# A change to a kernel

A Trainium2 kernel in Tile. Each change is traced through the code before it is run; then its result is given, and at the end why.

## The inputs

From the reference program:

~~~python
kernel_name = 'mk_gps_d2_gnn_r16_1d46fa'
~~~

The reference program's inputs, by name, type and shape:

~~~text
x: float32 [3125, 256]
src: int32 [100000]
dst: int32 [100000]
L0_gnn_W_ae: float32 [256, 512]
L0_gnn_b_ae: float32 [512]
L0_gnn_W1: float32 [512, 512]
L0_gnn_b1: float32 [512]
L0_gnn_W2: float32 [512, 256]
L0_gnn_b2: float32 [256]
L0_mix_Wq: float32 [256, 256]
L0_mix_Wkv: float32 [512, 256]
L0_mix_Wproj: float32 [256, 256]
L0_mix_bproj: float32 [256]
L0_ffn_W_gat: float32 [256, 16]
L0_ffn_att_src: float32 [4, 4]
L0_ffn_att_dst: float32 [4, 4]
L0_ffn_b_gat: float32 [16]
L0_ffn_ln_gamma: float32 [16]
L0_ffn_ln_beta: float32 [16]
L0_ffn_W1: float32 [4, 256, 512]
L0_ffn_b1: float32 [4, 512]
L0_ffn_W2: float32 [4, 512, 256]
L0_ffn_b2: float32 [4, 256]
L0_ffn_edge_index: int32 [2, 65536]
L1_gnn_W1: float32 [256, 256]
L1_gnn_W2: float32 [256, 256]
L1_mix_Wqkv: float32 [768, 256]
L1_mix_bqkv: float32 [768]
L1_mix_Wproj: float32 [256, 256]
L1_mix_bproj: float32 [256]
L1_mix_temperature: float32 [1, 8, 1, 1]
L1_ffn_Wr: float32 [256, 8]
L1_ffn_br: float32 [8]
L1_ffn_W1: float32 [8, 256, 256]
L1_ffn_b1: float32 [8, 256]
L1_ffn_g1: float32 [8, 256]
L1_ffn_be1: float32 [8, 256]
L1_ffn_m1: float32 [8, 256]
L1_ffn_v1: float32 [8, 256]
L1_ffn_W2: float32 [8, 256, 256]
L1_ffn_b2: float32 [8, 256]
L1_ffn_g2: float32 [8, 256]
L1_ffn_be2: float32 [8, 256]
L1_ffn_m2: float32 [8, 256]
L1_ffn_v2: float32 [8, 256]
L1_ffn_Wo: float32 [8, 256, 256]
L1_ffn_bo: float32 [8, 256]
~~~

## The kernel

This version passes the check below. Parts that the changes do not touch are left out, as marked.

~~~python
from contextlib import ExitStack
import concourse.bass as bass
import concourse.tile as tile
from concourse import mybir
from concourse._compat import with_exitstack
F32 = mybir.dt.float32
F32R = mybir.dt.float32r
BF16 = mybir.dt.bfloat16
F16 = mybir.dt.float16
I32 = mybir.dt.int32
AF = mybir.ActivationFunctionType
OP = mybir.AluOpType
AX = mybir.AxisListType
PSUM = bass.MemoryType.PSUM
DRAM = bass.MemoryType.DRAM
P = 128
N = 3125
C = 256
NT = 25
LAST = N - (NT - 1) * P
NPAD = NT * P
PITCH = NPAD
DUMP = NPAD * PITCH
QUAD = 4
PAIR = 2
FLAT1 = DUMP + QUAD * P
# ... lines 27 to 31 left out
BLK = 8
# ... lines 33 to 35 left out
def _room(e, n):
    import math
    out = []
    for d in range(0, n, BLK):
        m = e * (math.sqrt(min(d + BLK, n) / n) - math.sqrt(d / n))
        out.append(math.ceil((m + 4.5 * math.sqrt(m * (1 - m / e))) / P))
    return out
ROOM = _room(E0, N)
# ... lines 44 to 47 left out
HEADS, HD = 8, 32
# ... lines 49 to 54 left out
CH = [list(range(t, t + 4)) for t in range(0, 20, 4)] + [[20, 21], [22, 23, 24]]
# ... lines 56 to 63 left out
N_ROWS = _n
# ... lines 65 to 82 left out
def tile_gps_layers(ctx: ExitStack, tc: tile.TileContext, a: dict, out: bass.AP):
    nc = tc.nc
    PE, DVE, ACT, POOL = nc.tensor, nc.vector, nc.scalar, nc.gpsimd
    def pool(name, bufs=1, **kw):
# ... lines 87 to 90 left out
    def load_x():
# ... lines 92 to 97 left out
        nc.scalar.dma_start(x[:LAST, NT - 1, :], a["x"][(NT - 1) * P:N, :])
    rows = keep.tile([P, N_ROWS], F32, name="rows")
    cols = keep.tile([P, N_COLS], F32, name="cols")
    def load_consts():
        nc.scalar.dma_start(rows, a["rows"][:, :N_ROWS].to_broadcast([P, N_ROWS]))
        nc.scalar.dma_start(cols, a["cols"])
    def row_d(name):
        at, w = ROW_AT[name]
        return a["rows"][:, at:at + w]
    def row(name):
        at, w = ROW_AT[name]
        return rows[:, at:at + w]
    def col(name):
        at, w = COL_AT[name]
# ... lines 112 to 114 left out
    ident = keep.tile([P, P], F32, name="ident")
    DVE.tensor_scalar(ident, steps, 0.0, None, op0=OP.is_equal)
# ... lines 117 to 119 left out
    def load_w(p, name, k, rows=slice(None), **kw):
        w = a[name][rows]
# ... lines 122 to 151 left out
    def to_columns(ps, tag, xn, ts, dst):
        w = len(ts) * P
        for k in range(2):
            p = ps.tile([P, 512], F32, name="tr", tag=tag)
            for i in range(len(ts)):
                PE.transpose(p[:, i * P:(i + 1) * P], xn[:, i, k * P:(k + 1) * P], ident)
# ... lines 158 to 172 left out
    def columns_split(ps, tag, xn, ts, dst):
        w = len(ts) * P
        for k in range(2):
            p = ps.tile([P, 512], F32, name="tr", tag=tag)
            for i in range(len(ts)):
                PE.transpose(p[:, i * P:(i + 1) * P], xn[:, i, k * P:(k + 1) * P], ident)
            split(ACT, DVE, dst[0][:, k, :w], dst[1][:, k, :w], p[:, :w])
    def put(ts):
# ... lines 181 to 186 left out
        if full < n:
            nc.sync.dma_start(out[(NT - 1) * P:N, :], x[:LAST, NT - 1, :])
    def row_of(ps, tag, dst, src, w=P):
        n = len(src)
        p = ps.tile([P, 512], F32, name="rb", tag=tag)
        for i, s in enumerate(src):
            PE.transpose(p[:, i * P:(i + 1) * P], s.to_broadcast([P, P]), ident)
# ... lines 194 to 201 left out
    edge_w = edges.enter_context(pool("edge_w", bufs=3))
# ... lines 203 to 208 left out
    qT_d = dram.tile([2, P, NPAD], F32, name="qT_d")
# ... lines 210 to 219 left out
    def clear1():
        for q in range(2):
            flat = cnt1[q][0:DUMP, :].rearrange("(r p k c) o -> r p k (c o)", p=P, k=4, c=800)
            for r in range(flat.shape[0]):
                nc.sync.dma_start(flat[r], zero[:, None, :].to_broadcast([P, 4, 800]))
                yield
            nc.sync.dma_start(cnt1[q][DUMP:FLAT1, :].rearrange("(p c) o -> p (c o)", p=P), zero[:, :QUAD])
# ... lines 227 to 236 left out
    with pool("pre") as pp, pool("pre_w", bufs=2) as pw, pool("ps_pre", space=PSUM) as ps:
# ... lines 238 to 258 left out
        upto = pp.tile([112, NPAD], F32, name="upto")
        with nc.allow_low_precision("whole numbers below 4096"):
            POOL.iota(upto, pattern=[[1, NPAD]], base=0, channel_multiplier=0,
# ... lines 262 to 268 left out
        DVE.tensor_copy(ident16, ident)
# ... lines 270 to 283 left out
        for t in range(7):
            below = pw.tile([112, NPAD], F32R, name="below")
# ... lines 286 to 293 left out
        for b in range(7):
# ... lines 295 to 297 left out
            for i in range(n):
                c = 4 * b + i
                junk = pw.tile([P, P], BF16, name="junk")
                DVE.scalar_tensor_tensor(
                    junk[:, :P - 1], got[b][:, i, :P - 1], own[:, c:c + 1], ones[:, :P - 1],
# ... lines 303 to 308 left out
        nc.sync.dma_start(begin_d[0:NPAD, :].rearrange("(t p) o -> p (t o)", p=P), count[:, :NT])
        rest = begin_d.shape[0] - NPAD
        nc.sync.dma_start(begin_d[NPAD:, :].rearrange("(p c) o -> p (c o)", c=8), ends[:rest // 8, :])
# ... lines 312 to 321 left out
        DVE.scalar_tensor_tensor(place, place, float(NT), hi, op0=OP.mult, op1=OP.add)
# ... lines 323 to 326 left out
        DVE.tensor_copy(quad[:, :, :, 0, :], lo[:, :, :, None].to_broadcast([112, 7, P, 2]))
        DVE.tensor_copy(quad[:, :, :, 1, :], place[:, :, :, None].to_broadcast([112, 7, P, 2]))
# ... lines 329 to 354 left out
        DVE.tensor_scalar(bad[:112, 2:3], least[:, 2:3], float(N - 1), None, op0=OP.is_gt)
# ... lines 356 to 360 left out
        DVE.scalar_tensor_tensor(bad[:, 5:6], own[:, NT - 1:], float(N), bad[:, 5:6], op0=OP.is_ge, op1=OP.mult)
# ... lines 362 to 377 left out
    ps_key = edges.enter_context(pool("ps_key", space=PSUM))
    ps_cell = edges.enter_context(pool("ps_cell", space=PSUM))
    def blocks(p):
        wide = BLK * NT
        def rows_like(out_, values, first, r, w):
            DVE.tensor_tensor(
                out_.rearrange("p r (j q) -> p r j q", q=2),
                values[:, :, None, :].to_broadcast([P, r, w // 2, 2]),
                upto16[:, first:first + w].rearrange("p (j q) -> p j q", q=2)[:, None].to_broadcast([P, r, w // 2, 2]),
                op=OP.is_equal,
            )
        units, held = [], 0
        for j, r in enumerate(ROOM):
            if not units or held + r > 8:
                units.append([])
                held = 0
            units[-1].append(j)
            held += r
        for unit in units:
            many = sum(ROOM[j] for j in unit)
            e = p.tile([P, max(8, max(ROOM)), 4], F16, name="e", bufs=6)
            first = 0
            for j in unit:
                r = ROOM[j]
                at = nc.values_load(
                    begin[j // SLOTS[1]:j // SLOTS[1] + 1, j % SLOTS[1]:j % SLOTS[1] + 1],
                    engines=(mybir.EngineType.SP,), min_val=0, max_val=E0,
                    skip_runtime_bounds_check_because="a count of the edges",
                )
                nc.sync.dma_start(e[:, first:first + r, :], ed[bass.ds(at, P * r), :].rearrange("(p r) c -> p r c", p=P))
                first += r
            first, one = 0, None
            for j in unit:
                r = ROOM[j]
                acc = ps_cell.tile([P, 512], F32, name="cells")
                for i0 in range(0, r, 8):
                    n = min(8, r - i0)
                    if i0 or j == unit[0]:
                        m = n if r > 8 else many
                        one = p.tile([P, 8, P], F16, name="one", bufs=3)
                        rows_like(one[:, :m, :], e[:, first + i0:first + i0 + m, 0:2], 0, m, P)
                        base = first + i0
                    place = p.tile([P, 8, wide], F16, name="place", bufs=2)
                    rows_like(place[:, :n, :], e[:, first + i0:first + i0 + n, 2:4], j * BLK % TURN * NT, n, wide)
                    for i in range(n):
                        PE.matmul(acc[:, :wide], one[:, first + i0 + i - base, :], place[:, i, :],
                                  start=i0 + i == 0, stop=False, skip_group_check=True)
                first += r
                d0, d1 = j * BLK, min(N, (j + 1) * BLK)
                while d0 < d1:
                    t, n = d0 // P, min(d1, (d0 // P + 1) * P) - d0
                    at = (d0 - j * BLK) * NT + t
                    PE.matmul(
                        acc[:, at:at + (n - 1) * NT + 1:NT], ident16, ident16[:, d0 % P:d0 % P + n],
                        start=False, stop=True, skip_group_check=True,
                    )
                    d0 += n
                q = j % GROUP
                if q == 0:
                    stage = p.tile([P, NT, GROUP * BLK], F16, name="stage")
                ACT.copy(
                    stage[:, :, q * BLK:(q + 1) * BLK].rearrange("p k d -> p d k"),
                    acc[:, :wide].rearrange("p (d k) -> p d k", k=NT),
                )
                if q == GROUP - 1 or j == len(ROOM) - 1:
                    t = (j - q) * BLK // P
                    c = next(c for c, ts in enumerate(CH) if t in ts)
                    c0 = (t - CH[c][0]) * P
                    nc.gpsimd.dma_start(cnt0[c][:, :, c0:c0 + (q + 1) * BLK], stage[:, :, :(q + 1) * BLK])
                yield
    def keys1(p, key):
        ei = p.tile([P, 2, COLS1], I32, name="ei")
        nc.scalar.dma_start(ei, a["edge_index"].rearrange("s (p c) -> p s c", p=P))
        DVE.tensor_scalar(key, ei[:, 0, :], float(N - 1), float(PITCH), op0=OP.min, op1=OP.mult)
        DVE.scalar_tensor_tensor(key, ei[:, 1, :], float(N), key, op0=OP.min, op1=OP.add)
    def orders(p):
        order = p.tile([P, 2 * PAIR - 1, P], BF16, name="order")
        DVE.memset(order[:, :PAIR - 1, :], SEEN)
        DVE.memset(order[:, PAIR:, :], 1.0)
        DVE.tensor_scalar(order[:, PAIR - 1, :], steps, 0.0, SEEN, op0=OP.is_lt, op1=OP.mult)
        DVE.tensor_scalar(order[:, PAIR - 1, :], order[:, PAIR - 1, :], 1.0, None, op0=OP.max)
        return order
    def dumps(p, base, pitch):
        dump = p.tile([P, QUAD], F32, name="dump")
        POOL.iota(dump, pattern=[[1, QUAD]], base=base, channel_multiplier=pitch, allow_small_or_imprecise_dtypes=True)
# ... lines 463 to 480 stand in the diff
            idx = p.tile([P, QUAD], I32, name="idx")
            DVE.tensor_add(idx, cell, dump)
            add = p.tile([P, QUAD], mats[0].dtype, name="add" + str(mats[0].dtype))
            DVE.scalar_tensor_tensor(add, val, SEEN, val, op0=OP.is_lt, op1=OP.mult)
            for g0 in range(0, QUAD, PAIR):
                b = (c0 + g0) // PAIR % len(mats)
                now = []
                for g in range(g0, g0 + PAIR):
                    o = nc.gpsimd.indirect_dma_start(
                        out=mats[b], out_offset=bass.IndirectOffsetOnAxis(ap=idx[:, g:g + 1], axis=0),
                        in_=add[:, g:g + 1], in_offset=None, compute_op=OP.add,
                    )
                    for q in now:
                        tc.declare_no_dep(o.ins, q.ins, reason="the cells of a batch are distinct")
                    after(o, last[b])
                    now.append(o)
                last[b] = now
            yield
    def after(ins, others):
        for o in others:
            tc.add_manual_dep(
                ins.ins, o.ins.name,
                mybir.DependencyInfo(mybir.DependencyClass.Sync, mybir.DependencyReason.DATA),
                reason="adds to the same matrix",
            )
    def turns(work, n):
        for _ in range(n):
            next(work, None)
    def beside(one, two, n):
        for _ in one:
            turns(two, n)
        for _ in two:
            pass
    key1 = edge.tile([P, COLS1], F32, name="key1")
    with pool("drawn") as pp:
        keys1(pp, key1)
    count0 = Work(blocks(blk))
    count1 = Work(scatter(edge_w, ps_key, orders(edge), cnt1, key1, COLS1, dumps(edge, DUMP, QUAD)))
    def elu1(p, out_, in_, shape):
        m = p.tile(shape, F32, name="elu_m")
        ACT.activation(m, in_, AF.Relu, scale=-1.0)
        ACT.activation(m, m, AF.Exp, scale=-1.0)
        DVE.scalar_tensor_tensor(out_, in_, 0.0, m, op0=OP.max, op1=OP.add)
    wt = [conv_w.tile([P, 2, 512], F32R, name=f"wt{q}") for q in range(2)]
    w2 = [conv_w.tile([P, 4, C], F32R, name=f"w2{q}") for q in range(2)]
    cwp = [mix_k.tile([P, 2, C], F32R, name=f"cwp{q}") for q in range(2)]
    bpr = [mix_k.tile([1, C], F32R, name=f"bpr{q}") for q in range(2)]
    one_r = mix_k.tile([1, P], F32R, name="one_r")
    sums_k = mix_k.tile([P, 2, 4], F32, name="sums_k")
    gnn_f = ExitStack()
    fs = gnn_f.enter_context(pool("feats_f", side="right")).tile([P, NT, C], F32, name="feats_f")
    def scaled(fs, xn, t):
        ACT.activation(fs, xn, AF.Identity, scale=dinv[:, t:t + 1], bias=dinv[:, t:t + 1])
    with pool("mix") as mp, pool("mix_w", bufs=2) as mw, pool("ps_a", bufs=5, space=PSUM) as ps, \
            pool("ps_acc", space=PSUM) as psa:
        wkv, wq = [], []
        for w, name, wide in ((wq, "m0_wq", C), (wkv, "m0_wkv", 2 * C)):
            w_f = load_w(mw, name, 2, tag="xn", bufs=1)
            w += [mp.tile([P, 2, wide], F32R, name=f"{name}{q}") for q in range(2)]
            split(ACT, DVE, *w, w_f)
        wpr = load_w(mp, "m0_wproj", 2)
        ctx_ps = psa.tile([P, 2, 256], F32, name="ctx_ps")
        def project(ts):
            n, w, c0 = len(ts), len(ts) * P, ts[0] * P
            xn = layernorm(mw, ts, bufs=1, tag="xn")
            xT = [mw.tile([P, 2, 512], F32R, name=f"xT{q}") for q in range(2)]
            columns_split(ps, "a", xn, ts, xT)
            for i, t in enumerate(ts):
                scaled(fs[:, t, :], xn[:, i, :], t)
            qT = mw.tile([P, 2, 512], F32, name="qT")
            for g in range(2):
                qp = ps.tile([P, 512], F32, name="qp", tag="a")
                mm3(qp[:, :w], [[h[:, k, g * P:(g + 1) * P] for h in wq] for k in range(2)],
                    [[h[:, k, :w] for h in xT] for k in range(2)])
                elu1(mw, qT[:, g, :w], qp[:, :w], [P, w])
            nc.scalar.dma_start(qT_d[:, :, c0:c0 + w].rearrange("g p n -> p g n"), qT[:, :, :w])
            for i, t in enumerate(ts):
                r = rows_of(t)
                kvp = ps.tile([P, 512], F32, name="kvp", tag="a")
                mm3(kvp, [[h[:, k, i * P:(i + 1) * P] for h in xT] for k in range(2)],
# ... lines 561 to 577 left out
        waiting, s = [], 0
        for ts in CHUNKS:
            for item in project(ts):
# ... lines 581 to 584 left out
                waiting.append(item)
                if len(waiting) > 4:
                    context(*waiting.pop(0))
# ... lines 588 to 610 left out
        for j in range(4):
            tp = ps.tile([P, 512], F32, name="tp", tag="a")
            for k in range(2):
                PE.transpose(tp[:, k * P:(k + 1) * P], w_ae[:, k, j * P:(j + 1) * P], ident)
# ... lines 615 to 619 left out
        DVE.tensor_add(aeT, aeT, mean[:, :, None].to_broadcast([P, 4, C]))
        w_1 = [load_w(mw, "g0_w1", 2, rows=slice(q * C, (q + 1) * C), tag="xT1") for q in range(2)]
# ... lines 622 to 651 left out
    def weave(p, psa, fs, finish, beside=None, every=3, between=None):
        behind = iter(())
        for c, ts in enumerate(CH):
# ... lines 655 to 661 left out
            for _ in behind:
# ... lines 663 to 665 left out
        for _ in behind:
# ... lines 667 to 672 left out
    with pool("conv1_a", bufs=2) as ca, pool("conv1_w", bufs=2) as cw, \
# ... lines 674 to 710 left out
                nc.scalar.dma_start(f2_d[t], f2)
            yield
        with pool("mix2", bufs=1) as mw:
            def finish_mix():
                for ts in CHUNKS:
                    c0, n, w = ts[0] * P, len(ts), len(ts) * P
                    qT = mw.tile([P, 2, 512], F32, name="qT", bufs=2)
                    nc.scalar.dma_start(qT[:, :, :w], qT_d[:, :, c0:c0 + w].rearrange("g p n -> p g n"))
                    yield
                    dp = ps.tile([P, 512], F32, name="dp", tag="a")
                    for i in range(n):
                        for g in range(2):
                            PE.matmul(dp[:, 8 * i + 4 * g:8 * i + 4 * g + 4], qT[:, g, i * P:(i + 1) * P], sums_k[:, g, :],
                                      start=i == 0 and g == 0, stop=True, skip_group_check=True)
                    den = mw.tile([P, 4, 8], F32, name="den")
                    dv = den.rearrange("p i h -> p (i h)")[:, :8 * n]
                    DVE.tensor_scalar(dv, dp[:, :8 * n], 1e-6, None, op0=OP.max)
                    DVE.reciprocal(dv, dv)
                    yield
                    qs = [mw.tile([P, 2, 512], F32R, name=f"qs{q}") for q in range(2)]
                    for g in range(2):
                        bp = ps.tile([P, 512], F32, name="bp", tag="a")
                        wide = mw.tile([P, 4, 4, HD], F32, name="wide")
                        ACT.copy(wide[:, :n], den[:, :n, 4 * g:4 * g + 4, None].to_broadcast([P, n, 4, HD]))
                        for i in range(n):
                            PE.transpose(bp[:, i * P:(i + 1) * P], wide[:, i].rearrange("p h d -> p (h d)"), ident)
                        q = mw.tile([P, 512], F32, name="q_s", bufs=2)
                        DVE.tensor_mul(q[:, :w], bp[:, :w], qT[:, g, :w])
                        split(ACT, DVE, qs[0][:, g, :w], qs[1][:, g, :w], q[:, :w])
                        yield
                    for i, t in enumerate(ts):
                        r = rows_of(t)
                        yp = ps.tile([P, 512], F32, name="yp", tag="a")
                        mm3(yp[:, :C], [[h[:, g, i * P:(i + 1) * P] for h in qs] for g in range(2)],
                            [[h[:, g, :] for h in cwp] for g in range(2)], stop=False)
                        for q in range(2):
                            PE.matmul(yp[:, :C], one_r, bpr[q], start=False, stop=q == 1)
                        DVE.tensor_add(x[:r, t, :], yp[:r, :C], x[:r, t, :])
                        yield
            rest = Work(finish_mix())
            base1 = count1.done
            def between(c, n):
                s = c * (NT + 1) + n
                if c + 1 < len(CH):
                    d0, d1 = CH[c + 1][0] * P, min(N, CH[c + 1][-1] * P + P)
                    count0.upto(-(-(d0 + (d1 - d0) * (n + 1) // NT) // BLK))
                rest.upto(s // 3)
                count1.upto(base1 + s * LATER // 182)
            weave(ca, psc, feats, dense, between=between)
            rest.upto(1000)
            count0.upto(1000)
        block.close()
        with tc.If(nc.values_load(flag_i[0:1, 0:1]) != 0):
            flat0 = dram.tile([DUMP, 1], F32, name="flat0")
            with pool("any") as gp:
                wide = E0 // 125
                any0 = gp.tile([P, 800], F32, name="any0")
                DVE.memset(any0, 0.0)
                for k in range(NT):
                    nc.sync.dma_start(
                        flat0[k * P * NPAD:(k + 1) * P * NPAD, :].rearrange("(p k c) o -> p k (c o)", p=P, c=800),
                        any0[:, None, :].to_broadcast([P, 4, 800]),
                    )
                with nc.allow_non_contiguous_dma(reason="a diagonal"):
                    for t0, n, r in ((0, NT - 1, P), (NT - 1, 1, LAST)):
                        nc.sync.dma_start(
                            bass.AP(tensor=flat0.tensor, offset=flat0.offset + t0 * (NPAD + P),
                                    ap=[[NT * NPAD + 1, r], [NPAD + P, n], [1, 1]]),
                            ones[:r, :n, None],
                        )
                si = gp.tile([P, wide], I32, name="si")
                low = gp.tile([P, wide], I32, name="low")
                key0 = gp.tile([P, wide], F32, name="key0")
                DVE.memset(low, N)
                nc.sync.dma_start(low[:125], a["dst"].rearrange("(p c) -> p c", p=125))
                DVE.tensor_scalar(key0, low, float(N), 0.0, op0=OP.min, op1=OP.max)
                DVE.memset(si, 0)
                nc.sync.dma_start(si[:125], a["src"].rearrange("(p c) -> p c", p=125))
                DVE.tensor_scalar(si, si, float(N - 1), 0.0, op0=OP.min, op1=OP.max)
                DVE.tensor_scalar(low, si, P - 1, None, op0=OP.bitwise_and)
                DVE.scalar_tensor_tensor(key0, low, float(NT * NPAD), key0, op0=OP.mult, op1=OP.add)
                DVE.tensor_scalar(low, si, 7, None, op0=OP.logical_shift_right)
                DVE.scalar_tensor_tensor(key0, low, float(NPAD), key0, op0=OP.mult, op1=OP.add)
                for _ in scatter(edge_w, ps_key, orders(gp), [flat0], key0, wide, dumps(gp, N + 1, NT * NPAD)):
                    pass
                view = flat0.rearrange("(p t d) o -> p t (d o)", p=P, t=NT)
                dp = ps.tile([P, 512], F32, name="dp0", tag="a")
                for k in range(NT):
                    t_in = gp.tile([P, NPAD], F32, name="t_in")
                    nc.sync.dma_start(t_in, view[:, k, :])
                    for c, ts in enumerate(CH):
                        d0 = ts[0] * P
                        nc.sync.dma_start(cnt0[c][:, k, :], t_in[:, d0:d0 + len(ts) * P])
                    for t in range(NT):
                        PE.matmul(dp[:, t:t + 1], t_in[:, t * P:(t + 1) * P], ones[:, 0:1],
                                  start=k == 0 and t == 0, stop=k == NT - 1, skip_group_check=True)
                deg = gp.tile([P, NT], F32, name="deg")
                DVE.tensor_scalar(deg, dp[:, :NT], 1.0, None, op0=OP.max)
                rsqrt(gp, dinv, deg, [P, NT], "deg")
                for ts in CHUNKS:
                    r0, n = ts[0] * P, len(ts)
                    x_in = gp.tile([P, 4, C], F32, name="x_in")
                    if n < 4:
                        DVE.memset(x_in, 0.0)
                        nc.sync.dma_start(x_in[:LAST, 0, :], a["x"][r0:N, :])
                    else:
                        nc.sync.dma_start(x_in, a["x"][r0:r0 + 4 * P, :].rearrange("(t p) c -> p t c", p=P))
                    xn = layernorm(gp, range(n), x_in)
                    for i, t in enumerate(ts):
                        scaled(x_in[:, i, :], xn[:, i, :], t)
                    span = slice(ts[0], ts[0] + n)
                    split(ACT, DVE, feats[0][:, span], feats[1][:, span], x_in[:, :n])
            weave(ca, psc, feats, dense)
    gnn_a.close()
    with pool("feats20") as fa, pool("feats21") as fb, pool("conv2_a", bufs=2) as ca, pool("conv2_w", bufs=2) as cw, \
            pool("ps_d", space=PSUM) as psc, pool("ps_dw", bufs=4, space=PSUM) as ps:
        feats2 = [p.tile([P, NT, C], F32R, name=f"feats2{q}") for q, p in enumerate((fa, fb))]
        for t in range(NT):
            f2 = cw.tile([P, C], F32, name="f2", bufs=6)
            nc.scalar.dma_start(f2, f2_d[t])
            split(ACT, DVE, feats2[0][:, t, :], feats2[1][:, t, :], f2)
        def add(acc, ts):
            w = cols_of(ts)
            dr = scale_row(cw, ps, ts)
            yT = cw.tile([P, 2, 512], F32, name="yT")
            for f in range(2):
                DVE.tensor_mul(yT[:, f, :w], acc[f][:, :w], dr[:, :w])
                ACT.activation(yT[:, f, :w], yT[:, f, :w], AF.Sigmoid, bias=col("g0_b2")[:, f:f + 1])
            yield
            for i, t in enumerate(ts):
                r = rows_of(t)
                tp = ps.tile([P, 512], F32, name="tp", tag="a")
                for f in range(2):
                    PE.transpose(tp[:r, f * P:(f + 1) * P], yT[:, f, i * P:i * P + r], ident)
                DVE.tensor_add(x[:r, t, :], tp[:r, :C], x[:r, t, :])
                yield
        base1 = count1.done
        weave(ca, psc, feats2, add, between=lambda c, n: count1.upto(base1 + (c * (NT + 1) + n) * LATER // 182))
    count1.upto(1000)
    edges.close()
    gnn.close()
    gates = keep.tile([P, NT, NE0], F32, name="gates")
    y_d = dram.tile([NE0, NT, P, C], F32, name="y_d")
    gat = ExitStack()
    gp = gat.enter_context(pool("gat"))
    agg = gp.tile([P, NT, 20], F32, name="agg")
    a_s = gp.tile([P, NT, 4], F32, name="a_s")
    a_d = gp.tile([P, NT, 4], F32, name="a_d")
    hg = gp.tile([P, NT, 16], F32, name="hg")
    bad = gp.tile([P, 2], F32, name="bad_g")
    bad_i = gp.tile([1, 1], I32, name="bad_i")
    hv = hg.rearrange("p t (h n) -> p t h n", n=4)
    both = ExitStack()
    ep = both.enter_context(pool("moe"))
    ps = both.enter_context(pool("ps_e", bufs=2, space=PSUM))
    psy = both.enter_context(pool("ps_y0", space=PSUM))
    w1 = [ep.tile([P, NE0, 2, HID0], F32R, name=f"w1{q}") for q in range(2)]
    w2 = [ep.tile([P, NE0, 4, C], F32R, name=f"w2{q}") for q in range(2)]
    b2 = ep.tile([P, NE0, C], F32, name="b2")
    nc.scalar.dma_start(b2, a["f0_b2"][None].to_broadcast([P, NE0, C]))
    gw = both.enter_context(pool("gat_w", bufs=2))
    with pool("gat_x", bufs=2) as gx, pool("ps_gx", bufs=4, space=PSUM) as psx:
        for e in range(NE0):
            for hl, name, k in ((w1, "f0_w1", 2), (w2, "f0_w2", 4)):
                st = gx.tile([P, 1024], F32, name="w_st")
                sv = st.rearrange("p (k o) -> p k o", k=k)
                nc.scalar.dma_start(sv, a[name][e].rearrange("(k p) o -> p k o", p=P))
# ... lines 878 to 890 left out
        for dst, att in ((a_s, "att_src"), (a_d, "att_dst")):
            m = gx.tile([P, NT, 16], F32, name="dots_m")
            DVE.tensor_mul(m, hg, row(att)[:, None, :].to_broadcast([P, NT, 16]))
# ... lines 894 to 899 left out
        PE.transpose(tp[:4, :P], m4, ident)
# ... lines 901 to 903 left out
        PE.matmul(tp[:, :4], m1.to_broadcast([4, P]), ident[:4, :4], start=True, stop=True)
        top_s = gw.tile([P, 4], F32, name="top_s", bufs=1)
        DVE.tensor_copy(top_s, tp[:, :4])
        def per(t):
            return t[:, None, :].to_broadcast([P, NT, 4])
# ... lines 909 to 911 left out
        for q in range(2):
            ACT.activation(terms[:, :, :, q, 4], low, AF.Exp, scale=0.2 if q else 1.0)
            DVE.tensor_mul(terms[:, :, :, q, :4], hv, terms[:, :, :, q, 4:].to_broadcast([P, NT, 4, 4]))
# ... lines 915 to 936 left out
    def attention():
        for part in (list(range(9)), list(range(9, 17)), list(range(17, NT))):
# ... lines 939 to 947 left out
            for n in (3, 3, 3):
                banks.append((psg.tile([P, 512], F32, name=f"acc{len(banks)}"), at, min(w, at + n * P)))
                at += n * P
            for k in range(NT):
# ... lines 952 to 959 left out
                for h, signed in enumerate(SIGNED):
# ... lines 961 to 968 left out
                    marked.append(b)
# ... lines 970 to 976 left out
            for acc, s, e in banks:
# ... lines 978 to 981 left out
                for i in range(n):
                    r = rows_of(t0 + s // P + i)
                    PE.transpose(tp[:r, i * P:(i + 1) * P], aT[:, i * P:i * P + r], ident)
# ... lines 985 to 1038 left out
    with pool("gat_s") as gs, pool("ps_gs", space=PSUM) as pss:
# ... lines 1040 to 1060 left out
        for q, f in enumerate((e1, e2)):
            DVE.tensor_mul(sv[:, :, :, q, :], sv[:, :, :, q, :], f[:, :, :, None].to_broadcast([P, NT, 4, 5]))
# ... lines 1063 to 1066 left out
    with tc.If(nc.values_load(bad_i[0:1, 0:1]) != 0):
        cntT = dram.tile([NPAD, NPAD], F32, name="cntT")
        whole = dram.tile([FLAT1, 1], F32, name="whole")
        with pool("turned", bufs=2) as gw, pool("ps_t", bufs=4, space=PSUM) as ps:
            any1 = gw.tile([P, NPAD], F32, name="any1", bufs=1)
# ... lines 1072 to 1075 left out
            nc.sync.dma_start(whole[DUMP:FLAT1, :].rearrange("(p c) o -> p (c o)", p=P), any1[:, :QUAD])
# ... lines 1077 to 1082 left out
            key = gw.tile([P, COLS1], F32, name="key", bufs=1)
            keys1(gw, key)
            for _ in scatter(gw, ps, orders(gw), [whole], key, COLS1, dumps(gw, DUMP, QUAD)):
                pass
            for k in range(NT):
                c_in = gw.tile([P, 1, NPAD], F32, name="c_in")
                nc.sync.dma_start(c_in[:, 0, :], flat[k])
                t_out = gw.tile([P, NT, P], F32, name="t_out")
                for ts in CHUNKS:
                    tp = ps.tile([P, 512], F32, name="tp")
                    for i, t in enumerate(ts):
                        PE.transpose(tp[:, i * P:(i + 1) * P], c_in[:, 0, t * P:(t + 1) * P], ident)
                    ACT.copy(t_out[:, ts[0]:ts[0] + len(ts), :].rearrange("p t s -> p (t s)"), tp[:, :len(ts) * P])
                nc.sync.dma_start(cntT[:, k * P:(k + 1) * P].rearrange("(t p) s -> p t s", p=P), t_out)
        with pool("exact") as ep, pool("exact_w", bufs=2) as gw, pool("ps_x", bufs=4, space=PSUM) as ps, \
# ... lines 1098 to 1105 left out
            a_row = ep.tile([P, 4, NPAD], F32, name="a_row")
            for h in range(4):
                for ts in CHUNKS:
                    c0 = ts[0] * P
                    row_of(ps, "a", a_row[:, h, c0:c0 + len(ts) * P], [a_s[:, t, h:h + 1] for t in ts])
            half = NPAD // 2
            for ts in CHUNKS:
# ... lines 1113 to 1117 left out
                for i, t in enumerate(ts):
                    ct = gw.tile([P, NPAD], F32, name="ct", bufs=4)
                    nc.sync.dma_start(ct, cntT[t * P:(t + 1) * P, :])
                    cnt.append(ct)
                    part = gw.tile([P, 4], F32, name="part")
                    for q in range(2):
# ... lines 1124 to 1126 left out
                        for h in range(4):
                            junk = gw.tile([P, half], BF16, name="junk2", bufs=1)
                            DVE.tensor_tensor_reduce(
                                out=junk, in0=a_row[:, h, s], in1=pen, scale=1.0,
# ... lines 1131 to 1146 left out
                for k in range(NT):
                    cT = ps.tile([P, 512], F32, name="cT", tag="a")
                    for i in range(n):
                        PE.transpose(cT[:, i * P:(i + 1) * P], cnt[i][:, k * P:(k + 1) * P], ident)
# ... lines 1151 to 1167 left out
                for i, t in enumerate(ts):
                    r = rows_of(t)
                    PE.transpose(tp[:r, i * 32:i * 32 + 20], aT[:, i * P:i * P + r], ident[:20, :20])
# ... lines 1171 to 1173 left out
    with pool("gate", bufs=1) as gt:
        def small(name, w):
            return gt.tile([P, NT, w], F32, name=name)
        def over(t, w):
            return t[:, None, :].to_broadcast([P, NT, w])
# ... lines 1179 to 1182 left out
        DVE.tensor_mul(
            o.rearrange("p t (h n) -> p t h n", n=4), agg[:, :, :16].rearrange("p t (h n) -> p t h n", n=4),
            den[:, :, :, None].to_broadcast([P, NT, 4, 4]),
# ... lines 1186 to 1190 left out
        DVE.tensor_sub(o, o, mean[:, :, None].to_broadcast([P, NT, 16]))
# ... lines 1192 to 1198 left out
        DVE.tensor_mul(o, o, rs[:, :, None].to_broadcast([P, NT, 16]))
# ... lines 1200 to 1215 left out
        DVE.tensor_sub(sc, sc, best[:, :, None].to_broadcast([P, NT, 4]))
# ... lines 1217 to 1221 left out
        DVE.tensor_mul(gates, sc, tot[:, :, None].to_broadcast([P, NT, 4]))
# ... lines 1223 to 1236 left out
    qT_d = dram.tile([2, P, NPAD], F32, name="qT_d")
# ... lines 1238 to 1243 left out
    with pool("proj") as pp, pool("proj_w", bufs=2) as cw, pool("ps_q", bufs=4, space=PSUM) as ps, \
# ... lines 1245 to 1249 left out
        nc.scalar.dma_start(b_qkv, row_d("m1_bqkv").to_broadcast([P, 3 * C]))
# ... lines 1251 to 1254 left out
        def project(ts):
# ... lines 1256 to 1286 left out
            DVE.tensor_mul(fac[:, :n, :8], fac[:, :n, :8], tq[:, None, :].to_broadcast([P, n, 8]))
            DVE.tensor_scalar(fac[:, :n, 8:], fac[:, :n, 8:], S2 ** 0.5, None, op0=OP.mult)
            stage[ts[0]] = qk, v, fac
        def products(t, i, got):
# ... lines 1291 to 1293 left out
            DVE.tensor_mul(
                qn.rearrange("p (h d) -> p h d", d=HD), qk[:, i, :C].rearrange("p (h d) -> p h d", d=HD),
                fac[:, i, :8, None].to_broadcast([P, 8, HD]),
            )
            tp = ps.tile([P, 512], F32, name="tp", tag="a")
            for g in range(2):
                PE.transpose(tp[:, g * P:(g + 1) * P], qn[:, g * P:(g + 1) * P], ident)
# ... lines 1301 to 1304 left out
            for q in range(2):
                POOL.tensor_mul(
                    kk[:, :, q * HD:(q + 1) * HD], qk[:, i, C:].rearrange("p (h d) -> p h d", d=HD),
                    fac[:, i, 8:, None].to_broadcast([P, 8, HD]),
                )
            POOL.memset(kk[:, :, 64:65], 1.0)
            for g in range(2):
# ... lines 1312 to 1317 left out
                e.tensor_mul(
                    phi[:r, :, :16 * HD].rearrange("p h (d i) -> p h d i", i=HD), shifted,
                    two[:, :, None, :].to_broadcast([r, 4, 16, HD]),
# ... lines 1321 to 1336 left out
        for c, ts in enumerate(CHUNKS):
            work = project(ts)
            if c:
                prev = CHUNKS[c - 1]
                for i, t in enumerate(prev):
                    next(work, None)
                    for _ in products(t, i, stage[prev[0]]):
                        pass
            for _ in work:
                pass
        for i, t in enumerate(CHUNKS[-1]):
            for _ in products(t, i, stage[CHUNKS[-1][0]]):
# ... lines 1349 to 1355 left out
        for g in range(2):
            at = 82 * g
            ACT.activation(a_sb[:, g, :HD], acc_a[g][:, :HD], AF.Copy, scale=0.5 / N)
            ACT.activation(a_sb[:, g, HD:], acc_a[g][:, HD:], AF.Copy, scale=1.0 / N)
            DVE.tensor_scalar(vs[:, g:g + 1], acc_b[:, at + 48:at + 49], float(HD) / N, None, op0=OP.mult)
            DVE.tensor_scalar(ks[:, g:g + 1], acc_b[:, at + 81:at + 82], S2 / N, None, op0=OP.mult)
            for h in range(4):
                s = slice(h * HD, (h + 1) * HD)
                DVE.tensor_scalar(b_sb[s, g, h * HD:h * HD + 16], acc_b[s, at:at + 16], 1.0 / N, None, op0=OP.mult)
                DVE.tensor_scalar(l_sb[s, g, s], acc_b[s, at + 16:at + 48], S2 / N, None, op0=OP.mult)
                DVE.tensor_scalar(gram[s, g, s], acc_b[s, at + 49:at + 81], 0.5 / N, None, op0=OP.mult)
            tp = ps.tile([P, 512], F32, name="tk", tag="a")
            for q in range(4):
                PE.transpose(tp[:, q * P:(q + 1) * P], a_sb[:, g, q * P:(q + 1) * P], ident)
            ACT.copy(kvt[:, g].rearrange("p q n -> p (q n)"), tp)
            tp = ps.tile([P, 512], F32, name="tk2", tag="a")
            PE.transpose(tp[:, :P], b_sb[:, g, :], ident)
            PE.transpose(tp[:, P:2 * P], l_sb[:, g, :], ident)
# ... lines 1374 to 1379 left out
    with pool("conv3") as cp, pool("conv3_a", bufs=3) as ca, pool("conv3_w", bufs=2) as cw, \
            pool("ps_c3", bufs=2, space=PSUM) as psc, pool("ps_w3", bufs=4, space=PSUM) as ps:
        w12 = []
        for name in ("g1_w1", "g1_w2"):
            w_f = load_w(cp, name, 2)
            w12.append([cp.tile([P, 2, C], F32R, name=f"{name}{q}") for q in range(2)])
# ... lines 1386 to 1416 left out
    with pool("conv4") as cp, pool("conv4_a", bufs=2) as ca, pool("conv4_w", bufs=2) as cw, \
# ... lines 1418 to 1425 left out
        for h in range(4):
            s = slice(h * HD, (h + 1) * HD)
            for q in range(4):
                for d in range(4):
                    n = 4 * q + d
                    DVE.tensor_copy(turn[s, h, q, d * HD:(d + 1) * HD - n], ident[s, h * HD + n:(h + 1) * HD])
                    if n:
                        DVE.tensor_copy(turn[s, h, q, (d + 1) * HD - n:(d + 1) * HD], ident[s, h * HD:h * HD + n])
            for d in range(4):
                DVE.tensor_copy(turn[s, h, 4, d * HD:(d + 1) * HD], ident[s, s])
        iv = ident.rearrange("p (h q i) -> p h q i", h=4, q=2)
# ... lines 1437 to 1445 left out
        nc.scalar.dma_start(bias, row_d("m1_bproj").to_broadcast([P, C]))
        def attend(ts):
            w, c0 = cols_of(ts), ts[0] * P
            qT = cw.tile([P, 2, 512], F32, name="q4T", bufs=1)
            nc.sync.dma_start(qT[:, :, :w], qT_d[:, :, c0:c0 + w].rearrange("g p n -> p g n"))
# ... lines 1451 to 1459 left out
            for g in range(2):
# ... lines 1461 to 1474 left out
                for h in range(4):
# ... lines 1476 to 1478 left out
                    reps.append(rep)
                for q in range(4):
                    phis = []
                    for h in range(4):
# ... lines 1483 to 1485 left out
                        phis.append(phi)
# ... lines 1487 to 1510 left out
        def add(acc, ts):
# ... lines 1512 to 1516 left out
            for i, t in enumerate(ts):
                r = rows_of(t)
                tp = ps.tile([P, 512], F32, name="tp4", tag="a")
                for f in range(2):
                    PE.transpose(tp[:r, f * P:(f + 1) * P], sT[:, f, i * P:i * P + r], ident)
# ... lines 1522 to 1527 left out
        for _ in queries:
            pass
    l1.close()
    with pool("ffn") as fp, pool("ffn_w", bufs=2) as fw, pool("ps_f", bufs=4, space=PSUM) as ps, \
            pool("ps_y", space=PSUM) as psy:
        ws = []
        for name in ("f1_w1", "f1_w2", "f1_wo"):
# ... lines 1535 to 1539 left out
            ws.append(hl)
# ... lines 1541 to 1546 left out
        for i in "12":
# ... lines 1548 to 1555 left out
            DVE.tensor_add(bi, bi, col("be" + i))
            bn.append((sc, bi))
        gate_d = dram.tile([NE1, NPAD], F32, name="gate_d")
        def prepare(ts):
            n, w, c0 = len(ts), cols_of(ts), ts[0] * P
# ... lines 1561 to 1578 left out
            DVE.tensor_sub(ga, ga, red[:, :n, None].to_broadcast([P, n, 8]))
# ... lines 1580 to 1582 left out
            DVE.tensor_mul(ga, ga, red[:, :n, None].to_broadcast([P, n, 8]))
            tp = ps.tile([P, 512], F32, name="gt", tag="a")
            for i in range(n):
                PE.transpose(tp[:NE1, i * P:(i + 1) * P], gate[:, i, :], ident)
            gT = fw.tile([NE1, 512], F32, name="gT")
            ACT.copy(gT[:, :n * P], tp[:NE1, :n * P])
            nc.sync.dma_start(gate_d[:, c0:c0 + n * P], gT[:, :n * P])
# ... lines 1590 to 1602 left out
        def halves(src, name, w):
# ... lines 1604 to 1610 left out
        for s in range(len(items) + 2):
            if s < len(items):
                c, e = items[s]
                w = cols_of(CH[c])
                h1[s] = halves(hidden(0, e, got[c][0], w), "h1", w)
                if e == 4 and c + 1 < len(CH):
                    got[c + 1] = prepare(CH[c + 1])
            if 0 <= s - 1 < len(items):
                c, e = items[s - 1]
                w = cols_of(CH[c])
                hn = hidden(1, e, h1.pop(s - 1), w)
                gB = fw.tile([P, 512], F32, name="gB", bufs=3)
                c0 = CH[c][0] * P
                nc.sync.dma_start(gB[:, :w], gate_d[e:e + 1, c0:c0 + w].to_broadcast([P, w]))
                for f in range(2):
                    POOL.tensor_mul(hn[:, f, :w], hn[:, f, :w], gB[:, :w])
                h2[s - 1] = halves(hn, "h2", w)
            if 0 <= s - 2 < len(items):
# ... lines 1629 to 1635 left out
                h = h2.pop(s - 2)
# ... lines 1637 to 1645 left out
def _laid_out(i):
# ... lines 1647 to 1660 left out
    rows = {
# ... lines 1662 to 1671 left out
    room[1, (N - TURN) // BLK:] = -1e6
    got["room"] = np.ascontiguousarray(room.reshape(2, *SLOTS).transpose(1, 0, 2))
    got |= {k: np.ascontiguousarray(f[v].T) for k, v in turned.items()}
    got["rows"] = np.concatenate([f[rows[k]].reshape(1, -1) for k in ROW_AT], axis=1)
    got["cols"] = np.ascontiguousarray(
        np.concatenate([f[columns[k]].reshape(-1, P) for k, _ in COLUMNS], axis=0).T
    )
    return got
def kernel(**inputs):
# ... lines 1681 to 1687 left out
    out = nc.dram_tensor("out_x", (N, C), F32, kind="ExternalOutput").ap()
# ... lines 1689 to 1692 left out
~~~

## The check

Each version is built for the chip and then run in the instruction-level simulator with its race detector on. The run must end, and the outputs must be finite and agree with the reference within bounds. A version can fail by a data race, a semaphore race, a deadlock, NaN or inf, wrong values, a read of memory that it has not written, or a refusal by the build. The simulator fills memory that was never written with NaN and refuses most reads of bytes that still belong to an earlier tile. Tile gives a tile its slot at its first write; tiles of one tag take their slots in the order in which the code first writes them, while other ready work may be reordered; a deadlock over slots is found when the kernel is built.

## Change 1, to the kernel above

~~~diff
--- before.py
+++ after.py
@@ -463,18 +463,26 @@
         return dump
     def scatter(p, ps, order, mats, key, ncols, dump):
         last = [[] for _ in mats]
+        halves = ps.tile([P, 2, PAIR, P], F32, name="kp")
+        def rows(c0):
+            kp = halves[:, c0 // PAIR % 2]
+            for g in range(PAIR):
+                PE.transpose(kp[:, g, :], key[:, c0 + g:c0 + g + 1].to_broadcast([P, P]), ident)
+            return kp
+        ahead = [rows(0), rows(PAIR)]
         for c0 in range(0, ncols, QUAD):
-            kp = ps.tile([P, QUAD, P], F32, name="kp")
-            for g in range(QUAD):
-                PE.transpose(kp[:, g, :], key[:, c0 + g:c0 + g + 1].to_broadcast([P, P]), ident)
             val = p.tile([P, QUAD], F32, name="val")
             for g in range(QUAD):
-                g0, q = g // PAIR * PAIR, g % PAIR
+                q = g % PAIR
+                if q == 0:
+                    kp = ahead.pop(0)
                 junk = p.tile([P, PAIR, P], BF16, name="junk", bufs=2)
                 DVE.scalar_tensor_tensor(
-                    junk, kp[:, g0:g0 + PAIR, :], key[:, c0 + g:c0 + g + 1], order[:, PAIR - 1 - q:2 * PAIR - 1 - q, :],
+                    junk, kp, key[:, c0 + g:c0 + g + 1], order[:, PAIR - 1 - q:2 * PAIR - 1 - q, :],
                     op0=OP.is_equal, op1=OP.mult, accum_out=val[:, g:g + 1],
                 )
+                if q == PAIR - 1 and c0 + g + 1 + PAIR < ncols:
+                    ahead.append(rows(c0 + g + 1 + PAIR))
             cell = p.tile([P, QUAD], F32, name="cell")
             DVE.tensor_sub(cell, key[:, c0:c0 + QUAD], dump)
             DVE.scalar_tensor_tensor(cell, val, SEEN, cell, op0=OP.is_lt, op1=OP.mult)
~~~

### Trace

1. The diff has one hunk, inside `scatter`.
 - Removed: the per-trip `kp = ps.tile([P, QUAD, P], ...)` and its four transposes.
 - Added: `halves = ps.tile([P, 2, PAIR, P], F32, name="kp")`, made once per call of `scatter`.
 - Added: helper `rows(c0)`, which writes one half, `halves[:, c0 // PAIR % 2]`, with two transposes.
 - Added: `ahead = [rows(0), rows(PAIR)]`, a queue of two half views, popped at `q == 0`.
 - Altered: the DVE operand is now `kp`, a half of shape [P, 2, 128].
 - Added: a refill `rows(c0 + g + 1 + PAIR)` after the second read of a pair.

2. Sizes and shapes. `halves` is 2 x 2 x 128 x 4 = 2048 bytes per partition, one PSUM bank, the same as the old `kp` at 4 x 128 x 4. The DVE operand is [P, 2, 128], as is `junk`. `order[:, PAIR - 1 - q:2 * PAIR - 1 - q, :]` is 1:3 for q = 0 and 0:2 for q = 1, out of three, so it also has two rows. The instruction has one PSUM tensor input (`kp`); the scalar `key[:, ...]` and `order` are SBUF. Each transpose writes fp32 [P, 128] into PSUM. These are legal.

3. Do the halves carry the right columns? Before the loop, half 0 gets columns 0, 1 and half 1 gets columns 2, 3.
 - c0 = 0: g = 0 pops half 0, and g = 0, 1 read it. At g = 1 the test is 4 < ncols and `rows(4)` writes 4 // 2 % 2 = half 0, just read. g = 2 pops half 1; at g = 3 `rows(6)` writes 3 % 2 = half 1.
 - c0 = 4: pops are columns 4, 5 and then 6, 7. In general the pop at c0 + g returns columns c0 + g and c0 + g + 1.
 - Last trip, ncols a multiple of four: c0 = ncols - 4, g = 1 tests ncols < ncols, false, and g = 3 tests ncols + 2, false. Both remaining views were queued at c0 = ncols - 8 by ncols - 4 and ncols - 2. No pop meets an empty list.
 Values and indices agree with the old code.

4. Can PE writing one half collide with DVE reading the other, both in one bank? The Trainium skill's PSUM page says two engines on one bank and quadrant collide whatever bytes they touch. Both halves belong to one tile, and Tile orders accesses of two engines to the same bank within a tensor, so the transposes of `rows(4)` are held from the DVE reads of half 1. This costs overlap but makes no race. The transposes do not accumulate; a clear of the bank's written bits leaves the other half's data in place. Closed.

5. Lifetime. The old tile was born and last read before the trip's `yield`, so no `kp` was live across a suspension of the generator. `halves` is live from the first `rows(0)` until the last DVE read of the whole `scatter`. Question: does anyone else need the slot meanwhile?

6. The pool is `ps_key = edges.enter_context(pool("ps_key", space=PSUM))`. `def pool(name, bufs=1, **kw)` gives one slot. Its users are
 `count1 = Work(scatter(edge_w, ps_key, orders(edge), cnt1, key1, COLS1, ...))` and, in the first `tc.If`,
 `for _ in scatter(edge_w, ps_key, orders(gp), [flat0], key0, wide, ...)`.
 Both reach the same line with the same name "kp", thus the same tag and the same single slot.

7. Is `count1` suspended in the middle when the second `scatter` runs? The printed driving lines, in order:
 - before the If: `count1.upto(base1 + s * LATER // 182)` in `between`, s = c * (NT + 1) + n, seven chunks of 26 making the 182;
 - the If, with the second `scatter` run to its end;
 - after it: `base1 = count1.done`, a second weave with `count1.upto(base1 + (c * (NT + 1) + n) * LATER // 182)`, and then `count1.upto(1000)`.
 The values of `LATER` and `COLS1` and the body of `Work` are left out. The printed lines spread a further `LATER` units over the second weave, plus a flush, and `edges.close()` comes only after that. So the design has `count1` started before the If and unfinished at it.

8. Follow the slot. `count1`'s first unit writes `halves` A, which takes the only slot of "kp". At the If, A has two filled views in `ahead`, to be read by DVE after the If, and further `rows` writes to come. A's release depends on all its accessors, those in the second weave included.
 Inside the If, `scatter` makes `halves` B, and `rows(0)` is its first write, which needs a slot. The only one is A's, and it cannot be freed until the instructions after the If have run. The If is scheduled as one discrete unit, so those later instructions cannot be interleaved into it.
 B waits for A's release; A's last accessors stand behind the If that holds B.

9. Could this escape because the If is not taken on the drawn inputs? The slot is given when the kernel is scheduled, and both sides of that decision are traced regardless of `flag_i`. So the branch's runtime value does not matter; the cycle is met at build. Could A be written after B instead? No: tiles of one tag are first written in code order, and A's `rows(0)` is traced before the If. The old code closed this exact point, because each `kp` died before its `yield`.

10. The third call, `scatter(gw, ps, orders(gw), [whole], ...)`, uses "ps_t" with bufs=4 and runs to its end with no other "kp" user, after `edges.close()`. B of that pool has its own slot, and the bank count is as before, since the slot size is unchanged. Nothing fails there.

11. Weighing. Arithmetic, bank size, operand shapes and the PE/DVE order within the bank hold. The fault is the single "kp" slot, held by the suspended `count1` across the If whose own `scatter` needs it. It is met while the kernel is built, ahead of any simulated instruction. The remaining doubt is the unseen `LATER`: if `count1` were already exhausted before the If, the slot would be free, but the second weave's calls argue against that. The expected failure is a deadlock over a slot.

Verdict before the run: it deadlocks (chance of passing: 6 in 100).

### Result

The version deadlocked.

~~~text
DeadlockException: Deadlock detected!
Tile kp_11887 (needed by I-11833, BassTileConditionalBlock from kernel.py::771) is waiting for a slot of tag 'kp' (without tag= or offset=, a tile's tag is its name) of pool 'ps_key' (bufs=1); all of that tag's slots are held by kp_1741.
If the tiles on a line above must be live at the same time, raise bufs= for their tag or give some of them another tag.
  line 1697, in kernel: with tile.TileContext(nc) as tc:
~~~

## Trying a fix

Step 8 found this: `kp_1741` is its A, `kp_11887` its B, and I-11833, the conditional block, its If. B needs a bank outside tag "kp"; the "cells" bank of `ps_cell` has the same size and is idle after `count0.upto(1000)`.

~~~diff
--- before.py
+++ after.py
@@ -462,7 +462,7 @@
         POOL.iota(dump, pattern=[[1, QUAD]], base=base, channel_multiplier=pitch, allow_small_or_imprecise_dtypes=True)
         return dump
-    def scatter(p, ps, order, mats, key, ncols, dump):
+    def scatter(p, ps, order, mats, key, ncols, dump, tag="kp"):
         last = [[] for _ in mats]
-        halves = ps.tile([P, 2, PAIR, P], F32, name="kp")
+        halves = ps.tile([P, 2, PAIR, P], F32, name="kp", tag=tag)
         def rows(c0):
             kp = halves[:, c0 // PAIR % 2]
@@ -800,5 +800,5 @@
                 DVE.tensor_scalar(low, si, 7, None, op0=OP.logical_shift_right)
                 DVE.scalar_tensor_tensor(key0, low, float(NPAD), key0, op0=OP.mult, op1=OP.add)
-                for _ in scatter(edge_w, ps_key, orders(gp), [flat0], key0, wide, dumps(gp, N + 1, NT * NPAD)):
+                for _ in scatter(edge_w, ps_cell, orders(gp), [flat0], key0, wide, dumps(gp, N + 1, NT * NPAD), tag="cells"):
                     pass
                 view = flat0.rearrange("(p t d) o -> p t (d o)", p=P, t=NT)
~~~

A keeps the "kp" slot across the If, while B takes the "cells" slot, whose last user is traced before the If. Both tiles fill 2048 bytes, so no bank is added; the third call keeps its default tag. The remaining risk is another fault hidden by the deadlock, such as a left-out use of `ps_cell` or trouble from `halves` living across the If. Neither looks likely. Chance of passing: 87 in 100.

The patched version passed the check.

The run confirms that the branch's tile can take the "cells" slot and the check finds no second fault behind the deadlock, though the printed lines do not show whether the drawn inputs take the branch; nothing was run on a chip. `blocks` copies each `acc` out before its `yield`, so it holds no slot at the If whatever the left-out body of `Work` does; that no left-out line holds the slot there rests on the build, which met no deadlock. The patch cures the fault for the check and keeps both halves and the refill. The third `scatter` call needs no change.

## Why change 1 failed

The message states that B waits because the only slot of its tag is held by A. Tile orders the If as one unit, and each of A's later readers outside it writes a new `junk` tile of `edge_w`, a tag whose tiles the If's `scatter` writes earlier in code order, so they cannot run first and release the slot. Before the change, each `kp` was made, filled and read within one trip, ahead of `yield`, so a suspended `count1` held no slot of `ps_key`.

On a chip. The build stops while the instructions are being ordered, so no program exists and nothing reaches a chip.

The trace in hindsight. The forecast of the trace was right, by the cause the message reports. Steps 5 to 8 decided it, and they hold.

Step 3 assumed "ncols a multiple of four", while `COLS1` and `E0` are left out. Steps 7 and 8 rested on the unprinted `LATER` and the body of `Work`. The result settles the doubt in step 11: `count1` was not exhausted, since its tile still held the slot. It also bears out step 9, that the branch's runtime value does not matter for the build. Step 4's ordering of the two halves within one bank is not tested by the failure; the patched version keeps that code and passed.

To carry over. When a tile is moved out of a generator's loop so that it lives across `yield`, check every other call that takes the same tag from the same pool while the generator is suspended, above all one inside a `tc.If`, against `bufs`.
